# A change to a kernel

A Trainium2 kernel in raw Bass. Each change is traced through the code before it is run; then its result is given, and at the end why.

## The inputs

From the reference program:

~~~python
kernel_name = 'mk_prb_d1_jaxref_r8_d83dfd'
_drawn_inputs = setup_inputs
def setup_inputs(seed: int=0):
    np.random.seed(seed)
    _w = jnp.asarray
    def _L0_attn_setup():
        import jax, jax.numpy as jnp
        import numpy as np
        H = 32
        G = 8
        D = 128
        HID = 512
        THETA = 10000.0
        def _rope(x, pos):
            half = D // 2
            inv_freq = 1.0 / THETA ** (jnp.arange(0, half, dtype=jnp.float32) / half)
            ang = pos[:, None].astype(jnp.float32) * inv_freq[None, :]
            cos = jnp.cos(ang)[None, None]
            sin = jnp.sin(ang)[None, None]
            x1, x2 = (x[..., :half], x[..., half:])
            return jnp.concatenate([x1 * cos - x2 * sin, x1 * sin + x2 * cos], axis=-1)
        key = jax.random.key(seed)
        ks = jax.random.split(key, 9)
        s = 0.02
        return {'hidden_states': jax.random.normal(ks[0], (1, 256, HID), jnp.float32), 'Wq': jax.random.normal(ks[1], (HID, H * D), jnp.float32) * s, 'bq': jnp.zeros((H * D,), jnp.float32), 'Wk': jax.random.normal(ks[2], (HID, G * D), jnp.float32) * s, 'bk': jnp.zeros((G * D,), jnp.float32), 'Wv': jax.random.normal(ks[3], (HID, G * D), jnp.float32) * s, 'bv': jnp.zeros((G * D,), jnp.float32), 'Wo': jax.random.normal(ks[4], (H * D, HID), jnp.float32) * s, 'bo': jnp.zeros((HID,), jnp.float32)}
    _L0_attn_in = _L0_attn_setup()
    def _L0_ffn_setup():
        import jax, jax.numpy as jnp
        import numpy as np
        ALPHA = 32
        R = 16
        SCALING = ALPHA / R
        key = jax.random.key(seed)
        k1, k2, k3, k4 = jax.random.split(key, 4)
        B_, S, D = (4, 256, 512)
        H, r, O = (8, R, 512)
        x = jax.random.normal(k1, (B_, S, D), dtype=jnp.float32)
        A = jax.random.normal(k2, (H, r, D), dtype=jnp.float32) * 0.02
        Bm = jax.random.normal(k3, (H, O, r), dtype=jnp.float32) * 0.02
        Wr = jax.random.normal(k4, (H, D), dtype=jnp.float32) * 0.02
        br = jnp.zeros((H,), dtype=jnp.float32)
        return {'x': x, 'A': A, 'B': Bm, 'Wr': Wr, 'br': br}
    _L0_ffn_in = _L0_ffn_setup()
    _d = {'L0_attn_hidden_states': _L0_attn_in['hidden_states'], 'L0_attn_Wq': _L0_attn_in['Wq'], 'L0_attn_bq': _L0_attn_in['bq'], 'L0_attn_Wk': _L0_attn_in['Wk'], 'L0_attn_bk': _L0_attn_in['bk'], 'L0_attn_Wv': _L0_attn_in['Wv'], 'L0_attn_bv': _L0_attn_in['bv'], 'L0_attn_Wo': _L0_attn_in['Wo'], 'L0_attn_bo': _L0_attn_in['bo'], 'L0_ffn_A': _L0_ffn_in['A'], 'L0_ffn_B': _L0_ffn_in['B'], 'L0_ffn_Wr': _L0_ffn_in['Wr'], 'L0_ffn_br': _L0_ffn_in['br']}
    _x0 = _d['L0_attn_hidden_states']
    _d['L0_attn_hidden_states'] = jax.random.normal(jax.random.fold_in(jax.random.key(seed), 1), (1, 1024, 512), dtype=_x0.dtype)
    del _x0
    return _d
def setup_inputs(seed=0):
    import zlib
    import numpy as np
    out = dict(_drawn_inputs(seed))
    spreads = {'L0_attn_bq': (0.0, 0.8),
     'L0_attn_bk': (0.0, 0.8),
     'L0_attn_bv': (0.0, 0.1),
     'L0_attn_bo': (0.0, 0.1),
     'L0_ffn_br': (0.0, 0.1)}
    factors = {'L0_attn_Wq': 6.127, 'L0_attn_Wk': 5.973}
    for name, (base, spread) in spreads.items():
        noise = np.random.default_rng([zlib.crc32(name.encode()), seed]).standard_normal(out[name].shape)
        drawn = base * np.exp(spread * noise) if base else spread * noise
        out[name] = jnp.asarray(drawn.astype(out[name].dtype))
    for name, factor in factors.items():
        out[name] = (out[name] * factor).astype(out[name].dtype)
    return out
~~~

## The kernel

This version passes the check below. Parts that the changes do not touch are left out, as marked.

~~~python
from contextlib import ExitStack
import numpy as np
import concourse.bass as bass
from concourse import mybir
F32 = mybir.dt.float32
F32R = mybir.dt.float32r
ALU = mybir.AluOpType
ACT = mybir.ActivationFunctionType
AX = mybir.AxisListType
P = 128
S, HID = 1024, 512
H, G, D = 32, 8, 128
R = H // G
E, RANK = 8, 16
ER = E * RANK
KT = HID // P
NT = S // P
HALF = S // 2
BLOCKS = NT * (NT + 1) // 2
EPS = 1e-5
ROOT_SCALE = float(D) ** -0.25
FFN_SCALE = 2.0 * E
MASKED = -1e30
UNITS = 2 + R
K_UNIT, V_UNIT, Q_UNIT = 0, 1, 2
PAIR = 2
# ... lines 27 to 36 stand in the diff
def gap_job(ls, gap, final=False):
    gl, i = divmod(ls, NT)
    k, part = {(0, "A"): (0, 0), (0, "B"): (0, 1), (0, "C"): (1, 0),
               (1, "A"): (1, 1), (1, "B"): (2, 0), (1, "C"): (2, 1)}[i % 2, gap]
    c, unit = divmod(3 * (i // 2) + k, UNITS)
    job = (gl + c, 1 - c, unit)
    return None if final and job[0] >= PAIR else (job, part)
def ended_job(ls, gap, final=False):
    found = gap_job(ls, gap, final)
    return found[0] if found and found[1] == 1 else None
def v_turn(ls, final):
    gl, i = divmod(ls, NT)
    if i == V_TURN_STEPS[0]:
        job = (gl, 1)
    elif i == V_TURN_STEPS[1] and not (final and gl == PAIR - 1):
        job = (gl + 1, 0)
    else:
        return None
    return turn_local(ls, i, final) + 1, half_slot(*job), job
def job_index(it, gl, c, unit):
    return it * (2 * UNITS * PAIR) + 2 * UNITS * gl + UNITS * c + unit
def rope_index(it, gl, c, unit):
    return it * (2 * (UNITS - 1) * PAIR) + 2 * (UNITS - 1) * gl + (UNITS - 1) * c + max(0, unit - 1)
def staged(it, gl, c, unit):
# ... lines 61 to 67 stand in the diff
    return (it * PAIR + gl) * sum(half) + (half[0] if c else 0) + before - half[0]
def staged_job(it, ls, final):
    for gap in "AB":
        job = ended_job(ls, gap, final)
        if job and job[2] != V_UNIT and staged(it, *job):
            return job
# ... lines 74 to 76 left out
def turn_local(ls, t, final):
    gl, i = divmod(ls, NT)
    in_final = final and gl == PAIR - 1
    return gl * (BLOCKS + 2) + i * (i + 1) // 2 + t + (i > V_TURN_STEPS[0]) + (i > V_TURN_STEPS[1] and not in_final)
# ... lines 81 to 83 left out
    gl, i = divmod(ls, NT)
# ... lines 85 to 98 left out
    gl, i = divmod(ls, NT)
# ... lines 100 to 114 left out
def build(nc, x, wq, wk, wv, wo, biases, bo, cos_t, sin_t, aw, b_t, br, out):
    x_v = x.rearrange("a (n p) d -> p (a n) d", p=P)
    out_v = out.rearrange("a (n p) d -> p (a n) d", p=P)
    w_v = {K_UNIT: wk.rearrange("(k p) n -> p k n", p=P),
           V_UNIT: wv.rearrange("(k p) n -> p k n", p=P),
           Q_UNIT: wq.rearrange("(k p) n -> p k n", p=P)}
    aw_v = aw.rearrange("(k p) n -> p k n", p=P)
    with ExitStack() as ctx:
# ... lines 123 to 126 left out
        def sem(name):
            return ctx.enter_context(nc.semaphore(name))
        xT_hi = sb("xT_hi", [P, KT, S], F32R)
        xT_lo = sb("xT_lo", [P, KT, S], F32R)
# ... lines 131 to 136 left out
        w_hi = sb("w_hi", [P, UNITS, KT, D], F32R)
        w_lo = sb("w_lo", [P, UNITS, KT, D], F32R)
# ... lines 139 to 144 left out
        acc = sb("acc", [P, NT, HID])
# ... lines 146 to 148 left out
        rot = sb("rot", [P, 2, HALF])
        straight = sb("straight", [P, 2, HALF])
        vT = sb("vT", [P, HALF])
        ctx_hi = sb("ctx_hi", [P, R * P], F32R)
        ctx_lo = sb("ctx_lo", [P, R * P], F32R)
        bias_all = sb("bias_all", [P, G, UNITS])
        bias_now = sb("bias_now", [P, 2, UNITS])
# ... lines 156 to 161 left out
        mean_var = sb("mean_var", [P, NT, 2])
        std = sb("std", [P, NT])
        rstd = sb("rstd", [P, NT])
# ... lines 165 to 172 left out
        low = probs[:, 2, :].rearrange("p (n e) -> p n e", e=ER)
        bo_sb = probs[:, 3, HID:2 * HID]
        lowT = w_stage.rearrange("p s n t -> p (s n) t")
        bt_sb = vT[:, :]
        score_ps = [ps("score0", [P, S]), ps("score1", [P, S])]
        turn_ps = [ps("turn0", [P, HID]), ps("turn1", [P, HID])]
# ... lines 179 to 185 stand in the diff
        w_loaded = [sem("w_loaded0"), sem("w_loaded1")]
        wo_loaded = [sem("wo_loaded0"), sem("wo_loaded1")]
        out_stored = sem("out_stored")
        turned = sem("turned")
        scored = sem("scored")
        projected = sem("projected")
        block_summed = sem("block_summed")
        out_projected = sem("out_projected")
        gated_in = sem("gated_in")
# ... lines 195 to 198 left out
        v_taken = sem("v_taken")
        straight_set = sem("straight_set")
        swapped = sem("swapped")
# ... lines 202 to 206 left out
        turn_lo = sem("turn_lo")
# ... lines 208 to 213 left out
        cos_done = sem("cos_done")
        ctx_lo_done = sem("ctx_lo_done")
        acc_added = sem("acc_added")
        stats_done, mean_done, var_done, rstd_done = (sem(f"{x}_done") for x in ("stats", "mean", "var", "rstd"))
        xn_done = sem("xn_done")
        low_read = sem("low_read")
# ... lines 220 to 222 left out
        w_hi_done, w_split = sem("w_hi_done"), sem("w_split")
        wo_hi_done, wo_split = sem("wo_hi_done"), sem("wo_split")
        biases_set = sem("biases_set")
        bo_added = sem("bo_added")
        sin_done, rope_summed, rope_hi = sem("sin_done"), sem("rope_summed"), sem("rope_hi")
        roped = sem("roped")
# ... lines 229 to 234 stand in the diff
            h = unit - Q_UNIT
            return qT_hi[:, h, c * HALF:(c + 1) * HALF], qT_lo[:, h, c * HALF:(c + 1) * HALF]
        @block.sync
        def _(sp):
            def load_unit(g, u):
                view = w_v[min(u, Q_UNIT)]
                col = g * (R * D) + (u - Q_UNIT) * D if u >= Q_UNIT else g * D
                sp.dma_start(w_stage[:, u % 2], view[:, :, bass.ds(col, D)]).then_inc(w_loaded[u % 2], 16)
            def load_wo(g, h):
# ... lines 244 to 255 stand in the diff
                sp.wait_ge(w_split, u - 1)
                load_unit(0, u)
            for h in range(2, R):
                sp.wait_ge(wo_split, h - 1)
                load_wo(0, h)
            sp.wait_ge(turned, V_TURN + 1)
            sp.dma_start(bt_sb, b_t).then_inc(bt_loaded, 16)
            sp.wait_ge(ffn_out, NT)
            def one_pass(it, final):
                for gl in range(PAIR):
                    if final and gl == PAIR - 1:
                        break
                    for u in range(UNITS):
                        sp.wait_ge(w_split, it * (UNITS * PAIR) + UNITS * (gl + 1) + u - 1)
                        load_unit(it * PAIR + gl + 1, u)
                    for h in range(R):
                        sp.wait_ge(wo_split, it * (R * PAIR) + R * (gl + 1) + h - 1)
                        load_wo(it * PAIR + gl + 1, h)
            with sp.Fori(0, PASSES - 1) as it:
                one_pass(it, False)
            one_pass(PASSES - 1, True)
            for i in range(NT):
                sp.wait_ge(acc_added, NT + (G - 1) * NT + i + 1)
                sp.dma_start(out_v[:, i, :], acc[:, i, :]).then_inc(out_stored, 16)
            sp.wait_ge(out_stored, 16 * NT)
        @block.gpsimd
        def _(pool):
            def split_unit(it, gl, u):
                n = it * (UNITS * PAIR) + UNITS * gl + u
                pool.wait_ge(w_hi_done, n + 1)
                pool.tensor_tensor(w_lo[:, u], w_stage[:, u % 2], w_hi[:, u].bitcast(F32),
                                   ALU.subtract).then_inc(w_split, 1)
# ... lines 288 to 292 left out
            def rope(it, gl, c, unit, cos=False, sin=True):
                n = rope_index(it, gl, c, unit)
                b = rope_index(0, gl, c, unit) % 2
                hi, lo = split_dst(gl, c, unit)
                if sin:
                    pool.wait_ge(swapped, (n + 1) * 2)
                if cos:
                    pool.wait_ge(cos_done, n)
                    pool.tensor_tensor(straight[:, b], straight[:, b], cos_sb[:, c * HALF:(c + 1) * HALF],
                                       ALU.mult).then_inc(cos_done, 1)
                if sin:
                    pool.tensor_tensor(rot[:, b], rot[:, b], sin_sb[:, c * HALF:(c + 1) * HALF],
                                       ALU.mult).then_inc(sin_done, 1)
                pool.wait_ge(sin_done, n + 1)
                pool.wait_ge(cos_done, n + 1)
                pool.tensor_tensor(hi, straight[:, b], rot[:, b], ALU.add).then_inc(rope_hi, 1)
                pool.wait_ge(rope_hi, n + 1)
                pool.tensor_tensor(straight[:, b], straight[:, b], rot[:, b], ALU.add).then_inc(rope_summed, 1)
                pool.wait_ge(rope_summed, n + 1)
                pool.tensor_tensor(lo, straight[:, b], hi.bitcast(F32), ALU.subtract).then_inc(roped, 1)
            def set_biases(g, slot):
                pool.tensor_copy(bias_now[:, slot:slot + 1, :], bias_all[:, bass.ds(g, 1), :]).then_inc(biases_set, 1)
# ... lines 315 to 317 left out
            pool.affine_select(out=ident[:], in_=ident[:], compare_op=ALU.not_equal, fill=1.0, base=0,
                               pattern=[[-1, P]], channel_multiplier=1).then_inc(consts_done, 1)
            pool.affine_select(out=mask[:], in_=mask[:], compare_op=ALU.is_ge, fill=MASKED, base=0,
                               pattern=[[-1, P]], channel_multiplier=1).then_inc(consts_done, 1)
            pool.wait_ge(bias_loaded, 16)
            set_biases(0, 0)
            pool.wait_ge(bo_loaded, 16)
# ... lines 325 to 338 stand in the diff
                    gl, i = divmod(ls, NT)
                    in_final = final and gl == PAIR - 1
                    job = ended_job(ls, "C", final)
                    if job and job[2] != V_UNIT:
                        rope(it, *job)
                    if not in_final:
                        for u in SPLIT_UNITS.get(i, ()):
                            split_unit(it, gl + 1, u)
                        if i == 1:
                            set_biases(it * PAIR + gl + 1, (gl + 1) % 2)
                        if i in SPLIT_WO:
                            split_wo(it, gl + 1, SPLIT_WO[i])
                    if final and ls == STEPS - 1:
                        break
                    for gap in "AB":
                        job = ended_job(ls + 1, gap, final)
                        if job and job[2] != V_UNIT:
                            rope(it, *job, cos=(gap == "B"))
            with pool.Fori(0, PASSES - 1) as it:
                one_pass(it, False)
            one_pass(PASSES - 1, True)
        @block.scalar
        def _(act):
            def take_job(it, gl, c, unit, parts=(0, 1)):
# ... lines 363 to 382 stand in the diff
                b = rope_index(0, gl, c, unit) % 2
                m = D // 2
                to, frm = (slice(0, m), slice(m, D)) if part == 0 else (slice(m, D), slice(0, m))
                act.activation(rot[to, b, :], straight[frm, b, :], ACT.Copy).then_inc(swapped, 1)
            def exp_head(it, ls, h):
# ... lines 388 to 391 left out
                act.activation(probs[:, h, 0:w], score_ps[h % 2][:, b:b + w], ACT.Exp, bias=neg_max[:, h:h + 1],
                               accum_out=row_sum[:, h:h + 1]).then_inc(exps, 1)
            def v_turn_hi(it, u, slot):
                act.wait_ge(turned, it * (PAIR * (BLOCKS + 2)) + PRE_TURNS + u + 1)
                act.activation(v_hi[:, slot].rearrange("p b d -> p (b d)"), turn_ps[(PRE_TURNS + u) % 2][:, :],
# ... lines 397 to 403 left out
            act.dma_start(aw_sb[:], aw_v).then_inc(aw_loaded, 16)
            act.dma_start(bias_all[:], biases).then_inc(bias_loaded, 16)
            act.dma_start(br_sb[:], br.partition_broadcast(P)).then_inc(br_loaded, 16)
            act.dma_start(cos_sb[:], cos_t).then_inc(cos_loaded, 16)
            act.dma_start(sin_sb[:], sin_t).then_inc(sin_loaded, 16)
# ... lines 409 to 415 stand in the diff
                act.wait_ge(turned, u + 1)
                if n >= 2:
                    act.wait_ge(gated_in, n - 1)
                src = turn_ps[u % 2][:, :].rearrange("p (k t) -> p k t", k=KT)
# ... lines 420 to 432 stand in the diff
            act.activation(v_hi[:, 0].rearrange("p b d -> p (b d)"), turn_ps[V_TURN % 2][:, :],
                           ACT.Copy).then_inc(turn_hi, 1)
            take_x(6)
            take_job(0, 0, 0, Q_UNIT + 1)
            take_x(7)
            take_job(0, 0, 0, Q_UNIT + 2)
            act.wait_ge(gate_step, 3)
            act.activation(logits[:], logits[:], ACT.Exp).then_inc(gate_exp, 1)
            take_job(0, 0, 0, Q_UNIT + 3)
# ... lines 442 to 448 left out
            for part in range(2):
                swap_staged(0, *ended_job(0, "B"), part)
            def one_pass(it, final):
                for ls in range(STEPS):
                    gl, i = divmod(ls, NT)
                    in_final = final and gl == PAIR - 1
                    job = ended_job(ls, "C", final)
                    late_swap = staged_job(it, ls, final) if i > 0 else None
                    for t in range(i + 1):
                        u, p = turn_local(ls, t, final), block_local(ls, t)
                        act.wait_ge(turned, it * (PAIR * (BLOCKS + 2)) + PRE_TURNS + u + 1)
# ... lines 460 to 470 stand in the diff
                        v_turn_hi(it, v[0], v[1])
                    act.wait_ge(block_summed, it * (PAIR * BLOCKS) + block_local(ls, i) + 1 + PT_SLOTS)
                    act.activation(ctx_hi[:], ctx_ps[:, :], ACT.Copy).then_inc(ctx_hi_done, 1)
                    if final and ls == STEPS - 1:
                        break
                    act_norm = (ls + 1) % NT >= ACT_NORM
                    late = 1 in late_heads(ls + 1)
                    a_job, b_job = ended_job(ls + 1, "A", final), ended_job(ls + 1, "B", final)
# ... lines 479 to 490 left out
                    if b_job:
                        if b_job[2] == K_UNIT:
                            act.wait_ge(biases_set, it * PAIR + b_job[0] + 1)
                        take_job(it, *b_job)
                        if (ls + 1) % NT == 0:
                            for part in range(2):
                                swap_staged(it, *b_job, part)
# ... lines 498 to 501 left out
        def _(dve):
            def lo_part(out_lo, src_ps, hi):
                return dve.tensor_tensor(out_lo, src_ps, hi.bitcast(F32), ALU.subtract)
            def times_cos(it, gl, c, unit):
                n = rope_index(it, gl, c, unit)
                b = rope_index(0, gl, c, unit) % 2
                dve.wait_ge(swapped, (n + 1) * 2)
# ... lines 509 to 515 stand in the diff
                n = it * (STEPS * R) + ls * R + h
                w = (ls % NT + 1) * P
                dve.wait_ge(scored, n + 1)
                o = score_ps[h % 2][:, score_base(ls % NT):score_base(ls % NT) + w]
                dve.tensor_tensor(o[:, w - P:w], o[:, w - P:w], mask[:], ALU.add).then_inc(masked, 1)
                dve.wait_ge(masked, n + 1)
                dve.tensor_reduce(neg_max[:, h:h + 1], o, AX.X, ALU.max, negate=True).then_inc(max_done, 1)
            def invert(it, ls, h):
                n = it * (STEPS * R) + ls * R + h
                dve.wait_ge(exps, n + 1)
                dve.reciprocal(row_inv[:, h:h + 1], row_sum[:, h:h + 1]).then_inc(inv_done, 1)
# ... lines 527 to 539 left out
            def score_part(it, ls, final):
# ... lines 541 to 544 left out
                lo_part(ctx_lo[:], ctx_ps[:, :], ctx_hi[:]).then_inc(ctx_lo_done, 1)
# ... lines 546 to 554 left out
                a_job = ended_job(ls, "A", final)
                if act_norm:
                    row_max(it, ls, 3)
                if a_job and a_job[2] != V_UNIT and not staged(it, *a_job):
# ... lines 559 to 561 left out
                normalise(it, ls, 2)
                normalise(it, ls, 3)
            def unit_hi(it, gl, u):
                dve.wait_ge(w_loaded[u % 2], (it * (UNITS * PAIR // 2) + UNITS // 2 * gl + u // 2 + 1) * 16)
                dve.tensor_copy(w_hi[:, u], w_stage[:, u % 2]).then_inc(w_hi_done, 1)
            def rows_hi(it, gl, h):
# ... lines 568 to 584 stand in the diff
                    dve.wait_ge(turned, x_turn(n - 2) + 1)
                dve.tensor_scalar(xn[:, n % 2], acc[:, n, :], mean_var[:, n, 0:1], rstd[:, n:n + 1],
                                  ALU.subtract, ALU.mult).then_inc(xn_done, 1)
            def x_lo(n):
                u = x_turn(n)
                dve.wait_ge(turn_hi, u + 1)
                lo_part(xT_lo[:, :, n * P:(n + 1) * P],
                        turn_ps[u % 2][:, :].rearrange("p (k t) -> p k t", k=KT),
                        xT_hi[:, :, n * P:(n + 1) * P]).then_inc(turn_lo, 1)
            def take_low(n):
                dve.wait_ge(gated_in, n + 1)
                dve.tensor_copy(logits[:, n, :], score_ps[n % 2][:, ER:ER + E]).then_inc(low_read, 1)
                dve.tensor_copy(low[:, n, :], score_ps[n % 2][:, 0:ER]).then_inc(low_read, 1)
            def first_unit(u):
                unit_hi(0, 0, u)
                dve.wait_ge(w_hi_done, u + 1)
                dve.tensor_tensor(w_lo[:, u], w_stage[:, u % 2], w_hi[:, u].bitcast(F32),
                                  ALU.subtract).then_inc(w_split, 1)
            def first_rows(h):
                rows_hi(0, 0, h)
                dve.wait_ge(wo_hi_done, h + 1)
                dve.tensor_tensor(wo_lo[:, 0, h, :], wo_stage[:, h % 2, :], wo_hi[:, 0, h, :].bitcast(F32),
                                  ALU.subtract).then_inc(wo_split, 1)
            def first_rope(unit):
                times_cos(0, 0, 0, unit)
# ... lines 610 to 651 stand in the diff
            first_rows(1)
            first_rope(Q_UNIT + 2)
            take_low(6)
            take_low(7)
            dve.wait_ge(low_read, 2 * NT)
            dve.wait_ge(br_loaded, 16)
            dve.tensor_tensor(logits[:], logits[:], br_sb[:, None, :].to_broadcast([P, NT, E]), ALU.add)\
# ... lines 659 to 665 left out
            dve.tensor_reduce(gate_sum[:], logits[:], AX.X, ALU.add).then_inc(gate_step, 1)
            dve.wait_ge(gate_step, 4)
            dve.reciprocal(gate_inv[:], gate_sum[:]).then_inc(gate_step, 1)
# ... lines 669 to 678 left out
            def add_ffn(n):
                dve.wait_ge(ffn_out, n + 1)
                dve.wait_ge(bo_added, n + 1)
                dve.tensor_tensor(acc[:, n, :], ffn_ps[n % 3], acc[:, n, :], ALU.add).then_inc(acc_added, 1)
            first_rope(Q_UNIT + 3)
# ... lines 684 to 702 left out
            def v_turn_lo(it, u, slot):
                dve.wait_ge(turn_hi, it * (PAIR * (BLOCKS + 2)) + PRE_TURNS + u + 1)
                lo_part(v_lo[:, slot].rearrange("p b d -> p (b d)"), turn_ps[(PRE_TURNS + u) % 2][:, :],
                        v_hi[:, slot].rearrange("p b d -> p (b d)")).then_inc(turn_lo, 1)
            def add_output(it, ls):
                i = ls % NT
                dve.wait_ge(out_projected, it * STEPS + ls + 1)
                dve.tensor_tensor(acc[:, i, :], ctx_ps[:, :], acc[:, i, :], ALU.add).then_inc(acc_added, 1)
            def staged_cos(it, gl, c, unit):
                n = rope_index(it, gl, c, unit)
                b = rope_index(0, gl, c, unit) % 2
                dve.wait_ge(swapped, (n + 1) * 2)
# ... lines 715 to 726 stand in the diff
                for ls in range(STEPS):
                    gl, i = divmod(ls, NT)
                    in_final = final and gl == PAIR - 1
                    job = ended_job(ls, "C", final)
                    cos_job = staged_job(it, ls, final) if ended_job(ls, "A", final) else None
                    for t in range(i + 1):
                        u, p = turn_local(ls, t, final), block_local(ls, t)
# ... lines 734 to 744 stand in the diff
                        v_turn_lo(it, v[0], v[1])
                    if final and ls == STEPS - 1:
                        dve.wait_ge(ctx_hi_done, it * STEPS + ls + 1)
                        lo_part(ctx_lo[:], ctx_ps[:, :], ctx_hi[:]).then_inc(ctx_lo_done, 1)
                    else:
                        score_part(it, ls + 1, final)
# ... lines 751 to 755 left out
        def _(pe):
            def output(gl, heads):
                for h in heads:
                    w_h, w_l = wo_hi[:, gl % 2, h, :], wo_lo[:, gl % 2, h, :]
                    c_h, c_l = ctx_hi[:, h * P:(h + 1) * P], ctx_lo[:, h * P:(h + 1) * P]
                    pe.matmul(ctx_ps[:, :], c_h, w_h, start=(h == 0), stop=False)
                    pe.matmul(ctx_ps[:, :], c_h, w_l, start=False, stop=False)
                    last = pe.matmul(ctx_ps[:, :], c_l, w_h, start=False, stop=(h == R - 1))
                return last
# ... lines 765 to 783 stand in the diff
            def fill(it, ls, gap, final=False):
                found = gap_job(ls, gap, final)
                if found:
                    project(it, *found)
            def score(it, ls, h):
                gl, i = divmod(ls, NT)
                n = it * (STEPS * R) + ls * R + h
                if not (isinstance(n, int) and n < 2):
                    pe.wait_ge(exps, n - 1)
                if i % (NT // 2) == 0:
                    pe.wait_ge(roped, rope_index(it, gl, i // (NT // 2), Q_UNIT + h) + 1)
                q_hi, q_lo = qT_hi[:, h, i * P:(i + 1) * P], qT_lo[:, h, i * P:(i + 1) * P]
                base = score_base(i)
                for first, last_block in score_parts(i):
                    m = (last_block - first) * P
                    o = score_ps[h % 2][:, base + first * P:base + first * P + m]
                    k_hi, k_lo = (key_blocks(t, gl, first, last_block) for t in (kT_hi, kT_lo))
                    pe.matmul(o, q_hi, k_hi, start=True, stop=False)
                    pe.matmul(o, q_hi, k_lo, start=False, stop=False)
                    last = pe.matmul(o, q_lo, k_hi, start=False, stop=True)
                last.then_inc(scored, 1)
            def turn_v(u):
                for b in range(HALF // P):
                    last = pe.transpose(turn_ps[u % 2][:, b * P:(b + 1) * P], vT[:, b * P:(b + 1) * P], ident[:])
                last.then_inc(turned, 1)
            pe.wait_ge(consts_done, 1)
            pe.wait_ge(aw_loaded, 16)
            def gate_in(n):
                pe.wait_ge(xT_f_done, n + 1)
                if n >= 2:
                    pe.wait_ge(low_read, 2 * (n - 1))
                for k in range(KT):
                    last = pe.matmul(score_ps[n % 2][:, 0:ER + E], xT_f[:, n % 2, k, :], aw_sb[:, k, :],
                                     start=(k == 0), stop=(k == KT - 1))
                last.then_inc(gated_in, 1)
            def turn_x(n):
                u = x_turn(n)
                pe.wait_ge(xn_done, n + 1)
                if u >= 2:
                    pe.wait_ge(turn_lo, u - 1)
                for k in range(KT):
                    last = pe.transpose(turn_ps[u % 2][:, k * P:(k + 1) * P], xn[:, n % 2, k * P:(k + 1) * P],
                                        ident[:])
                    if n == 0 and k < PT_SLOTS:
                        last.then_inc(block_summed, 1)
                last.then_inc(turned, 1)
# ... lines 830 to 834 left out
            gate_in(0)
            turn_x(2)
            gate_in(1)
            turn_x(3)
            pe.wait_ge(turn_lo, 4)
            first_job(K_UNIT)
            gate_in(2)
            turn_x(4)
            first_job(V_UNIT)
            gate_in(3)
            turn_x(5)
            first_job(Q_UNIT)
            pe.wait_ge(v_taken, 1)
            pe.wait_ge(turn_lo, V_TURN - 1)
            turn_v(V_TURN)
            gate_in(4)
            turn_x(6)
# ... lines 852 to 861 stand in the diff
                if n % 4 == 3:
                    last.then_inc(low_turned, 1)
            def ffn(n):
                if n == 0:
                    pe.wait_ge(bt_loaded, 16)
                    pe.wait_ge(lowT_done, 1)
                if n == 2:
                    pe.wait_ge(lowT_done, 2)
# ... lines 870 to 881 stand in the diff
            ffn(4)
            ffn(5)
            score(0, 0, 3)
            ffn(6)
            ffn(7)
            fill(0, 0, "B")
            def one_pass(it, final):
                for ls in range(STEPS):
                    gl, i = divmod(ls, NT)
                    in_final = final and gl == PAIR - 1
                    turns = it * (PAIR * (BLOCKS + 2)) + PRE_TURNS
                    def turn(t, heads=range(R)):
                        u = turn_local(ls, t, final)
                        if heads[0] == 0:
                            pe.wait_ge(turn_lo, turns + u - 1)
                        if t == 2 and has_rest(ls):
                            pe.wait_ge(rest_done, rest_index(it, ls) + 1)
                        for h in heads:
                            last = pe.transpose(turn_ps[(PRE_TURNS + u) % 2][:, h * P:(h + 1) * P],
                                                probs[:, h, t * P:(t + 1) * P], ident[:])
                        if heads[-1] == R - 1:
                            last.then_inc(turned, 1)
# ... lines 904 to 910 left out
                    fill(it, ls, "C", final)
                    last_step = final and ls == STEPS - 1
                    v = v_turn(ls, final)
                    for t in range(i + 1):
                        if t == i and v:
                            pe.wait_ge(v_taken, v_index(it, *v[2]) + 1)
                            pe.wait_ge(turn_lo, turns + v[0] - 1)
                            turn_v(PRE_TURNS + v[0])
                        if t == i and not last_step:
                            score(it, ls + 1, 0)
# ... lines 921 to 925 left out
                        pe.wait_ge(turn_lo, turns + u + 1)
                        slot, b = half_slot(gl, t // (NT // 2)), t % (NT // 2)
                        pe.matmul(ctx_ps[:, :], v_hi[:, slot, b, :], pT_hi[:, p % PT_SLOTS, :],
                                  start=(t == 0), stop=False)
                        pe.matmul(ctx_ps[:, :], v_lo[:, slot, b, :], pT_hi[:, p % PT_SLOTS, :],
                                  start=False, stop=False)
                        last = pe.matmul(ctx_ps[:, :], v_hi[:, slot, b, :], pT_lo[:, p % PT_SLOTS, :],
                                         start=False, stop=(t == i))
                        last.then_inc(block_summed, 1)
                    if not last_step:
                        score(it, ls + 1, 1)
                        fill(it, ls + 1, "A", final)
                        score(it, ls + 1, 2)
# ... lines 939 to 942 left out
                    if not last_step:
                        score(it, ls + 1, 3)
                        if i % 2 == 1:
                            fill(it, ls + 1, "B", final)
                    output(gl, (1, 2, 3)).then_inc(out_projected, 1)
                    if i % 2 == 0:
                        fill(it, ls + 1, "B", final)
# ... lines 950 to 952 left out
def rope_tables():
# ... lines 954 to 956 left out
    cos, sin = ((ROOT_SCALE * f(ang)).astype(np.float32) for f in (np.cos, np.sin))
    return np.concatenate([cos, cos]), np.concatenate([-sin, sin])
# ... lines 959 to 983 left out
~~~

## The check

Each version is built for the chip and then run in the instruction-level simulator with its race detector on. The run must end, and the outputs must be finite and agree with the reference within bounds. A version can fail by a data race, a semaphore race, a deadlock, NaN or inf, wrong values, a read of memory that it has not written, or a refusal by the build. The simulator fills memory that was never written with NaN and refuses most reads of bytes that still belong to an earlier tile.

## Change 1, to the kernel above

~~~diff
--- before.py
+++ after.py
@@ -27,10 +27,14 @@
 PASSES = G // PAIR
 STEPS = PAIR * NT
 PT_SLOTS = 3
+X_TILES = 2
 PRE_TURNS = NT + 1
 V_TURN = 6
 V_TURN_STEPS = (1, 5)
 CTX_EARLY = 6
+SWAP_FROM = 0
+C_TAKE = 1
+ROWS_BLOCK = 2
 ACT_NORM = 4
 SPLIT_UNITS = {2: (0, 1), 3: (2, 3), 4: (4, 5)}
 SPLIT_WO = {4: 0, 5: 1, 6: 2, 7: 3}
@@ -61,7 +65,7 @@
     ahead = isinstance(it, int) and it == 0 and gl == 0 and c == 0
     return not ahead and staged_local(c, unit)
 def staged_local(c, unit):
-    return unit in (K_UNIT, Q_UNIT + 1) or (c == 0 and unit == Q_UNIT + 2)
+    return unit in (K_UNIT, Q_UNIT + 1)
 def staged_index(it, gl, c, unit):
     half = [sum(staged_local(j, u) for u in range(UNITS)) for j in range(2)]
     before = sum(staged_local(c, u) for u in range(unit))
@@ -179,7 +183,7 @@
         ctx_ps = ps("ctx", [P, HID])
         proj_ps = ps("proj", [P, HALF])
         ffn_ps = [ctx_ps[:, :], score_ps[0][:, HID:S], score_ps[1][:, HID:S]]
-        x_loaded = [sem("x_loaded0"), sem("x_loaded1")]
+        x_loaded = [sem(f"x_loaded{c}") for c in range(NT // X_TILES)]
         aw_loaded, bias_loaded, br_loaded = sem("aw_loaded"), sem("bias_loaded"), sem("br_loaded")
         cos_loaded, sin_loaded = sem("cos_loaded"), sem("sin_loaded")
         bt_loaded, bo_loaded = sem("bt_loaded"), sem("bo_loaded")
@@ -229,6 +233,9 @@
         block = ctx.enter_context(nc.Block())
         def probs_sem(ls, h):
             return late_probs_done if h in late_heads(ls) else probs_done
+        def job_ps(it, gl, c, unit):
+            ahead = isinstance(it, int) and it == 0 and gl == 0 and c == 0
+            return ctx_ps if ahead and unit % 2 == 1 else proj_ps
         def split_dst(gl, c, unit):
             if unit == K_UNIT:
                 return kT_hi[:, half_slot(gl, c), :], kT_lo[:, half_slot(gl, c), :]
@@ -244,12 +251,14 @@
                 sp.dma_start(wo_stage[:, h % 2, :], wo[bass.ds(g * (R * D) + h * D, D), :])\
                     .then_inc(wo_loaded[h % 2], 16)
             def load_x(c):
-                sp.dma_start(acc[:, c * NT // 2:(c + 1) * NT // 2, :],
-                             x_v[:, c * NT // 2:(c + 1) * NT // 2, :]).then_inc(x_loaded[c], 16)
+                tiles = slice(c * X_TILES, (c + 1) * X_TILES)
+                sp.dma_start(acc[:, tiles, :], x_v[:, tiles, :]).then_inc(x_loaded[c], 16)
             load_x(0)
+            load_x(1)
             load_unit(0, 0)
             load_unit(0, 1)
-            load_x(1)
+            load_x(2)
+            load_x(3)
             load_wo(0, 0)
             load_wo(0, 1)
             for u in range(2, UNITS):
@@ -325,14 +334,24 @@
             def add_bo(n):
                 pool.wait_ge(xn_done, n + 1)
                 pool.tensor_tensor(acc[:, n, :], acc[:, n, :], bo_sb, ALU.add).then_inc(bo_added, 1)
-            for n in range(4):
-                add_bo(n)
+            add_bo(0)
+            split_unit(0, 0, 2)
+            add_bo(1)
+            split_unit(0, 0, 3)
             pool.wait_ge(cos_loaded, 16)
             pool.wait_ge(sin_loaded, 16)
-            for n, u in enumerate((K_UNIT, *range(Q_UNIT, UNITS))):
-                rope(0, 0, 0, u, sin=False)
-                if 4 + n < NT:
-                    add_bo(4 + n)
+            rope(0, 0, 0, K_UNIT, sin=False)
+            split_unit(0, 0, 4)
+            rope(0, 0, 0, Q_UNIT, sin=False)
+            split_unit(0, 0, 5)
+            rope(0, 0, 0, Q_UNIT + 1, sin=False)
+            add_bo(2)
+            add_bo(3)
+            rope(0, 0, 0, Q_UNIT + 2, sin=False)
+            add_bo(4)
+            rope(0, 0, 0, Q_UNIT + 3, sin=False)
+            for n in range(5, NT):
+                add_bo(n)
             rope(0, *ended_job(0, "B"), cos=True)
             def one_pass(it, final):
                 for ls in range(STEPS):
@@ -363,20 +382,21 @@
                 if 0 in parts:
                     act.wait_ge(projected, job_index(it, gl, c, unit) + 1)
                 bias = bias_now[:, gl % 2, unit:unit + 1]
+                src = job_ps(it, gl, c, unit)
                 if unit == V_UNIT:
-                    act.activation(vT[:, :], proj_ps[:, :], ACT.Identity, bias=bias).then_inc(v_taken, 1)
+                    act.activation(vT[:, :], src[:, :], ACT.Identity, bias=bias).then_inc(v_taken, 1)
                     return
                 n = rope_index(it, gl, c, unit)
                 b = rope_index(0, gl, c, unit) % 2
                 if 0 in parts and not (isinstance(n, int) and n < 2):
                     act.wait_ge(roped, n - 1)
                 if staged(it, gl, c, unit):
-                    act.activation(straight[:, b, :], proj_ps[:, :], ACT.Identity, bias=bias).then_inc(straight_set, 1)
+                    act.activation(straight[:, b, :], src[:, :], ACT.Identity, bias=bias).then_inc(straight_set, 1)
                     return
                 m = D // 2
                 for part in parts:
                     to, frm = (slice(0, m), slice(m, D)) if part == 0 else (slice(m, D), slice(0, m))
-                    act.activation(rot[to, b, :], proj_ps[frm, :], ACT.Identity, bias=bias[frm]).then_inc(swapped, 1)
+                    act.activation(rot[to, b, :], src[frm, :], ACT.Identity, bias=bias[frm]).then_inc(swapped, 1)
             def swap_staged(it, gl, c, unit, part):
                 if part == 0:
                     act.wait_ge(straight_set, staged_index(it, gl, c, unit) + 1)
@@ -409,7 +429,7 @@
             act.dma_start(bo_sb, bo.partition_broadcast(P)).then_inc(bo_loaded, 16)
             def take_std(c):
                 act.wait_ge(var_done, c + 1)
-                tiles = slice(c * NT // 2, (c + 1) * NT // 2)
+                tiles = slice(c * X_TILES, (c + 1) * X_TILES)
                 act.activation(std[:, tiles], std[:, tiles], ACT.Sqrt).then_inc(std_done, 1)
             def take_x(n):
                 u = x_turn(n)
@@ -420,13 +440,17 @@
                 act.activation(xT_f[:, n % 2], src, ACT.Copy).then_inc(xT_f_done, 1)
                 act.activation(xT_hi[:, :, n * P:(n + 1) * P], src, ACT.Copy).then_inc(turn_hi, 1)
             take_std(0)
-            for n in range(4):
-                take_x(n)
+            take_x(0)
             take_std(1)
+            take_x(1)
+            take_x(2)
+            take_x(3)
+            take_std(2)
             act.wait_ge(biases_set, 1)
             take_job(0, 0, 0, K_UNIT)
             take_x(4)
             take_job(0, 0, 0, V_UNIT)
+            take_std(3)
             take_x(5)
             take_job(0, 0, 0, Q_UNIT)
             act.wait_ge(turned, V_TURN + 1)
@@ -460,11 +484,12 @@
                         act.wait_ge(block_summed, it * (PAIR * BLOCKS) + p + 1)
                         act.activation(pT_hi[:, p % PT_SLOTS, :], turn_ps[(PRE_TURNS + u) % 2][:, :],
                                        ACT.Copy).then_inc(turn_hi, 1)
-                        if late_swap and t < 2:
-                            swap_staged(it, *late_swap, t)
-                        if job and t == min(i, 2):
+                        for part in range(2 if late_swap else 0):
+                            if t == min(i, SWAP_FROM + part):
+                                swap_staged(it, *late_swap, part)
+                        if job and t == min(i, C_TAKE):
                             take_job(it, *job, parts=(0,))
-                        if job and t == min(i, 3) and job[2] != V_UNIT:
+                        if job and t == min(i, C_TAKE + 1) and job[2] != V_UNIT:
                             take_job(it, *job, parts=(1,))
                     v = v_turn(ls, final)
                     if v:
@@ -509,7 +534,7 @@
                 if not (isinstance(n, int) and n < 2):
                     dve.wait_ge(roped, n - 1)
                     dve.wait_ge(cos_done, n)
-                dve.scalar_tensor_tensor(straight[:, b], proj_ps[:, :], bias_now[:, gl % 2, unit:unit + 1],
+                dve.scalar_tensor_tensor(straight[:, b], job_ps(it, gl, c, unit)[:, :], bias_now[:, gl % 2, unit:unit + 1],
                                          cos_sb[:, c * HALF:(c + 1) * HALF], ALU.add, ALU.mult)\
                     .then_inc(cos_done, 1)
             def row_max(it, ls, h):
@@ -568,17 +593,20 @@
                 dve.wait_ge(wo_loaded[h % 2], (it * (R * PAIR // 2) + R // 2 * gl + h // 2 + 1) * 16)
                 dve.tensor_copy(wo_hi[:, gl % 2, h, :], wo_stage[:, h % 2, :]).then_inc(wo_hi_done, 1)
             def stats_of(c):
-                tiles = slice(c * NT // 2, (c + 1) * NT // 2)
+                tiles = range(c * X_TILES, (c + 1) * X_TILES)
                 dve.wait_ge(x_loaded[c], 16)
-                for n in range(c * NT // 2, (c + 1) * NT // 2):
+                for n in tiles:
                     dve.bn_stats(stats[:, n, :], acc[:, n, :]).then_inc(stats_done, 1)
-                for n in range(c * NT // 2, (c + 1) * NT // 2):
+                for n in tiles:
                     dve.wait_ge(stats_done, n + 1)
                     dve.bn_aggr(mean_var[:, n, :], stats[:, n, :]).then_inc(mean_done, 1)
-                dve.wait_ge(mean_done, (c + 1) * NT // 2)
-                dve.tensor_scalar(std[:, tiles], mean_var[:, tiles, 1], EPS, None, ALU.add).then_inc(var_done, 1)
+                dve.wait_ge(mean_done, tiles.stop)
+                cols = slice(tiles.start, tiles.stop)
+                dve.tensor_scalar(std[:, cols], mean_var[:, cols, 1], EPS, None, ALU.add).then_inc(var_done, 1)
+            def invert_std(c):
+                cols = slice(c * X_TILES, (c + 1) * X_TILES)
                 dve.wait_ge(std_done, c + 1)
-                dve.reciprocal(rstd[:, tiles], std[:, tiles]).then_inc(rstd_done, 1)
+                dve.reciprocal(rstd[:, cols], std[:, cols]).then_inc(rstd_done, 1)
                 dve.wait_ge(rstd_done, c + 1)
             def normal_x(n):
                 if n >= 2:
@@ -610,42 +638,48 @@
                 b = rope_index(0, 0, 0, unit) % 2
                 dve.tensor_tensor(rot[:, b], rot[:, b], sin_sb[:, 0:HALF], ALU.mult).then_inc(sin_done, 1)
             stats_of(0)
+            invert_std(0)
             normal_x(0)
             normal_x(1)
+            stats_of(1)
             first_unit(0)
+            invert_std(1)
+            normal_x(2)
             x_lo(0)
-            normal_x(2)
+            normal_x(3)
             x_lo(1)
-            normal_x(3)
+            take_low(0)
+            stats_of(2)
             first_unit(1)
-            take_low(0)
             x_lo(2)
             take_low(1)
+            invert_std(2)
             x_lo(3)
-            stats_of(1)
             normal_x(4)
             normal_x(5)
-            first_unit(2)
-            take_low(2)
+            unit_hi(0, 0, 2)
             dve.wait_ge(cos_loaded, 16)
             dve.wait_ge(sin_loaded, 16)
             dve.wait_ge(biases_set, 1)
             first_rope(K_UNIT)
+            take_low(2)
+            stats_of(3)
             x_lo(4)
+            unit_hi(0, 0, 3)
+            invert_std(3)
             normal_x(6)
-            first_unit(3)
             take_low(3)
             x_lo(5)
-            normal_x(7)
-            first_unit(4)
             first_rope(Q_UNIT)
             dve.wait_ge(turn_hi, V_TURN + 1)
             lo_part(v_lo[:, 0].rearrange("p b d -> p (b d)"), turn_ps[V_TURN % 2][:, :],
                     v_hi[:, 0].rearrange("p b d -> p (b d)")).then_inc(turn_lo, 1)
+            unit_hi(0, 0, 4)
+            normal_x(7)
             take_low(4)
             x_lo(6)
-            first_unit(5)
             first_rope(Q_UNIT + 1)
+            unit_hi(0, 0, 5)
             take_low(5)
             x_lo(7)
             first_rows(0)
@@ -715,12 +749,13 @@
                 dve.wait_ge(cos_done, n)
                 dve.tensor_tensor(straight[:, b], straight[:, b], cos_sb[:, c * HALF:(c + 1) * HALF],
                                   ALU.mult).then_inc(cos_done, 1)
-            def next_weights(it, ls):
+            def next_weights(it, ls, t):
                 gl, i = divmod(ls, NT)
-                for u in SPLIT_UNITS.get(i, ()):
-                    dve.wait_ge(projected, job_index(it, gl, 1, u) + 1)
-                    unit_hi(it, gl + 1, u)
-                if i in SPLIT_WO:
+                for n, u in enumerate(SPLIT_UNITS.get(i, ())):
+                    if t == (1, i)[n]:
+                        dve.wait_ge(projected, job_index(it, gl, 1, u) + 1)
+                        unit_hi(it, gl + 1, u)
+                if i in SPLIT_WO and t == ROWS_BLOCK:
                     dve.wait_ge(out_projected, it * STEPS + ls)
                     rows_hi(it, gl + 1, SPLIT_WO[i])
             def one_pass(it, final):
@@ -734,11 +769,11 @@
                         dve.wait_ge(turn_hi, it * (PAIR * (BLOCKS + 2)) + PRE_TURNS + u + 1)
                         lo_part(pT_lo[:, p % PT_SLOTS, :], turn_ps[(PRE_TURNS + u) % 2][:, :],
                                 pT_hi[:, p % PT_SLOTS, :]).then_inc(turn_lo, 1)
-                        if t == 1 and not in_final:
-                            next_weights(it, ls)
+                        if not in_final:
+                            next_weights(it, ls, t)
                         if cos_job and t == 2:
                             staged_cos(it, *cos_job)
-                        if job and t == min(i, 4) and job[2] != V_UNIT:
+                        if job and t == min(i, C_TAKE + 2) and job[2] != V_UNIT:
                             times_cos(it, *job)
                     v = v_turn(ls, final)
                     if v:
@@ -765,19 +800,25 @@
             def project(it, job, part):
                 gl, c, unit = job
                 if part == 0:
-                    if unit == V_UNIT + 1:
+                    if isinstance(it, int) and it == 0 and gl == 0 and c == 0:
+                        if unit == V_UNIT + 2:
+                            pe.wait_ge(v_taken, 1)
+                        elif unit >= 2:
+                            pe.wait_ge(cos_done, max(1, unit - 2))
+                    elif unit == V_UNIT + 1:
                         pe.wait_ge(v_taken, v_index(it, gl, c) + 1)
                     elif unit > 0 and staged(it, gl, c, unit - 1):
                         pe.wait_ge(straight_set, staged_index(it, gl, c, unit - 1) + 1)
-                    elif not (isinstance(it, int) and it == 0 and gl == 0 and c == 0 and unit == 0):
+                    else:
                         pe.wait_ge(cos_done, rope_index(it, gl, c, unit) + (unit == V_UNIT))
                     if c == 0:
                         pe.wait_ge(w_split, it * (UNITS * PAIR) + UNITS * gl + unit + 1)
                 cols = slice(c * HALF, (c + 1) * HALF)
+                o = job_ps(it, gl, c, unit)
                 for k in (range(KT // 2) if part == 0 else range(KT // 2, KT)):
-                    pe.matmul(proj_ps[:, :], w_hi[:, unit, k, :], xT_hi[:, k, cols], start=(k == 0), stop=False)
-                    pe.matmul(proj_ps[:, :], w_hi[:, unit, k, :], xT_lo[:, k, cols], start=False, stop=False)
-                    last = pe.matmul(proj_ps[:, :], w_lo[:, unit, k, :], xT_hi[:, k, cols],
+                    pe.matmul(o[:, :], w_hi[:, unit, k, :], xT_hi[:, k, cols], start=(k == 0), stop=False)
+                    pe.matmul(o[:, :], w_hi[:, unit, k, :], xT_lo[:, k, cols], start=False, stop=False)
+                    last = pe.matmul(o[:, :], w_lo[:, unit, k, :], xT_hi[:, k, cols],
                                      start=False, stop=(k == KT - 1))
                 if part == 1:
                     last.then_inc(projected, 1)
@@ -852,10 +893,15 @@
             first_job(Q_UNIT + 1)
             gate_in(5)
             turn_x(7)
+            gate_in(6)
             first_job(Q_UNIT + 2)
-            gate_in(6)
             gate_in(7)
             first_job(Q_UNIT + 3)
+            pe.wait_ge(low_read, 2 * NT)
+            score(0, 0, 0)
+            score(0, 0, 1)
+            pe.wait_ge(turn_lo, PRE_TURNS)
+            fill(0, 0, "A")
             pe.wait_ge(gate_step, 8)
             for n in range(NT):
                 last = pe.transpose(score_ps[n // 4][:, HID + n % 4 * P:HID + (n % 4 + 1) * P], low[:, n, :], ident[:])
@@ -870,12 +916,9 @@
                 if n >= 3:
                     pe.wait_ge(acc_added, n - 2)
                 pe.matmul(ffn_ps[n % 3], lowT[:, n, :], bt_sb, start=True, stop=True).then_inc(ffn_out, 1)
-            score(0, 0, 0)
+            pe.wait_ge(cos_done, UNITS - 1)
             ffn(0)
             ffn(1)
-            score(0, 0, 1)
-            pe.wait_ge(turn_lo, PRE_TURNS)
-            fill(0, 0, "A")
             ffn(2)
             ffn(3)
             score(0, 0, 2)
~~~

### Trace

**Step 1, hunks in order.**
- Constants: X_TILES=2, SWAP_FROM=0, C_TAKE=1, ROWS_BLOCK=2.
- `staged_local`: Q_UNIT+2 with c=0 is no longer staged; touches `straight_set` counts.
- `x_loaded`: four semaphores, two tiles each; `load_x` order changes.
- `job_ps`: the first six jobs alternate `proj_ps` and `ctx_ps`.
- Pool prologue: `split_unit` 2..5 moves here; `add_bo` is spread out.
- ACT: `src` replaces `proj_ps`; `take_std` has four chunks; swap and C-take blocks are parametrised.
- DVE: `times_cos` source, `stats_of`/`invert_std` split, prologue reordered, `next_weights` spread by t, C cos at min(i,3).
- PE: waits of `project`, its destination, gate_in(6) earlier, scores 0/1 and fill A ahead of the low transposes, a cos_done wait before ffn(0).

**Step 2, staging.** Is the index still dense? `half` becomes [2,2] (K and Q_UNIT+1). For (0,0,1,K): 0+2+0-2=0, and for (0,0,1,Q_UNIT+1) it is 1; (0,1,0,K) gives 4+0+0-2=2. Dense, in job order.
Who now takes Q_UNIT+2 with c=0? It has sequence index 10, so i=7, k=1, ending in gap A. In `score_part` the branch `a_job[2] != V_UNIT and not staged(it, *a_job)` now covers it; Pool ropes gap A with cos=False, so exactly one cos increment comes from DVE. `cos_job` needs an ended A and a staged job: odd steps end A, and their B is part 0, so it is always None. The count stays one per rope. The next project (unit 5) falls to `else` and waits cos_done ≥ rope_index, base+4, which includes this cos. The ACT lines for a_job are left out; c=1 already used an unstaged Q_UNIT+2 at i=3. At i=7 `row_max(it, ls, 3)` precedes the cos; PE issues score 3 before fill B, so no circle shows.

**Step 3, the two projection banks.** Both are [P,512] fp32, one bank each. Users: K proj, V ctx, Q0 proj, Q1 ctx, Q2 proj, Q3 ctx.
- unit 0 and 1: no wait; no printed line before them writes either bank.
- unit 2: `max(1, unit - 2)` = 1, K's cos. `times_cos` waits `swapped, (n + 1) * 2` first, so ACT's two reads are also over.
- unit 3: `v_taken` 1, V's only reader of ctx.
- unit 4: cos_done 2, Q0. unit 5: cos_done 3, Q1.

Could another increment meet these? Pool's first cos increment waits `cos_done, n` with n=5, so values 1..5 are DVE's in order. Fill A then waits cos_done 5, past Q2's reads of proj. ffn(0) writes ctx after `cos_done, UNITS - 1` = 5, Q3's last read.
Does `job_ps` agree across engines? All callers pass integer 0,0,0; loop jobs with c=0 have gl≥1, so they use proj. The DVE and ACT operands remain PSUM plus SBUF scalars, one PSUM tensor each.

**Step 4, weight splits between engines.** SP loads unit u after w_split u-1: unit 2 after 1, unit 4 after 3 (Pool's split of unit 2), unit 5 after 4. Pool's split waits `w_hi_done, n + 1`, which DVE's `unit_hi` gives. DVE produces w_split 1 and 2 and only then unit_hi(2), so Pool's third increment cannot come early. PE waits w_split unit+1.
`lowT` aliases `w_stage`: could it be written while Pool still reads unit 5? PE passed w_split 6 in first_job(Q_UNIT+3), before the transposes that feed `lowT`. Ordered.

**Step 5, layer norm chunks.** Chunk c covers columns 2c,2c+1; `tiles.stop` = 2,4,6,8 matches mean_done. normal_x(2),(3) follow invert_std(1), 4 and 5 follow invert_std(2), 6 and 7 follow invert_std(3). No unwritten rstd is read.

**Step 6, prologue for circular waits.** DVE invert_std(1) needs ACT take_x(0), which needs turned 1 and normal_x(0): done. invert_std(2) needs take_x(3): turned 4, with turn_x(3) wanting xn_done 4 and turn_lo 2, both earlier on DVE; gated_in 2 wants xT_f_done 2 only.
first_rope(K) needs turn_lo 4: x_lo(3) is earlier. x_lo(4) needs take_x(4), gated_in 3; gate_in(2) wants low_read 2. invert_std(3) needs take_job(V): projected 2, w_split 2, no later DVE work; var_done 4 comes from stats_of(3) just before.
first_rope(Q0) needs w_split 3: Pool did add_bo(0) and split 2. unit_hi(4) needs SP unit 4, after w_split 3. Pool blocks at split 4 until then, with rope K done; first_rope(Q1) needs roped 1 only. normal_x(7) needs turned 6. gate_in(6) wants low_read 10, take_low(4), and xT_f_done 7; both precede. gate_in(7) wants 12, take_low(5), which needs gated_in 6 from gate_in(5), earlier on PE. first_rope(Q2) wants roped 2: rope Q0 sits before split 5. Everything advances.

**Step 7, scores ahead of the gates.** score(0,0,0) writes the first 128 columns from `score_base(0)`, a definition left out. `low_read, 2 * NT` frees both logits regions. h=0 wants roped 2, h=1 roped 3. Transposes and ffn write columns HID:S, the second bank; in the old order ffn(1) followed the unread score 0, which points to base in the first bank.
probs heads 0 and 1 may be written earlier; `low` is head 2 and `bo_sb` head 3. Head 2's score still follows the transposes.
Fill A now stands before the transposes and waits cos_done 5. Would DVE wait for `low_turned` before first_rope(Q_UNIT+3)? Lines 659-665 and 669-678 are left out. The printed neighbours are gate_step work, and PE's wait for gate_step 8 is met by that chain; nothing printed shows such a wait. ACT takes Q3 after gate_step 3 and one Exp, with no PE dependency beyond projected.

**Step 8, add_bo.** add_bo 5..7 follows rope Q3, whose sin comes from first_rope(Q3). add_ffn waits `bo_added, n + 1`, and first_rope(Q3) comes before any add_ffn call. No circle.

**Step 9, loop placements.** next_weights: i=2 gives t=1,2; i=3 t=1,3; i=4 t=1,4; each t exists once. Rows at t=2 for i=4..7 exist. At i=4 rows come before unit 5; SP issued wo 0 after unit 5's load, which needed only the split of unit 3 (i=3). Pool's split 5 then split_wo just runs later.
Projected waits: unit 5 of c=1 ends in i=3 gap C, before i=4.
C take: i=1 gives part 0, part 1 and cos all at t=1; i≥3 gives t=1, 2, 3. PE's fill C precedes the block loop. take_job's roped n-1 for Q3 is Q1's rope, swapped one step earlier. `late_swap` is even i≥2: t=0 and 1, as before.

**Step 10, weighing.** The riskiest new access is PE's reuse of `ctx_ps` for projections; `pe.wait_ge(cos_done, max(1, unit - 2))`, `v_taken` and `cos_done, UNITS - 1` close it. What remains is the unseen gate and lowT code against the earlier fill A, which would be a hang. The forecast is a pass.

Verdict before the run: it passes the check (chance of passing: 83 in 100).

### Result

The version passed the check.

## Why change 1 passed

A near version failed with a data race:

~~~text
PsumBankConflict: PSUM bank conflict (core 0): DVE READ(score0) and the earlier PE WRITE(score0) both use PSUM bank 0, partitions 0-31, and nothing orders them: the earlier instruction is PE instruction #143 and engine DVE is only synchronized with PE instructions through #124.
Prior Instruction I-4998 :  PE Matmult out=[dt.float32@score0_set:[[1024, 128], [1, 256]]] in=[dt.float32r@kT_hi_set:[[1536, 128], [1, 256]], dt.float32r@qT_lo_set:[[4096, 128], [1, 128]]] start_tensor_calc=False stop_tensor_calc=True tile_size=(128, 128) tile_position=(0, 0)  update:S[scored]++1
[cut]
~~~

From that version to this one:

~~~diff
--- before.py
+++ after.py
@@ -898,4 +898,5 @@
             gate_in(7)
             first_job(Q_UNIT + 3)
+            pe.wait_ge(low_read, 2 * NT)
             score(0, 0, 0)
             score(0, 0, 1)
~~~

The weakest place is the early `score(0, 0, 0)` and `score(0, 0, 1)`. They write `score_ps[0]` and `score_ps[1]`, whose first columns hold the gate results that DVE copies in `take_low`: `score_ps[n % 2][:, ER:ER + E]` and `score_ps[n % 2][:, 0:ER]`. In the kernel before the change the first score came after `pe.wait_ge(gate_step, 8)`, and DVE's gate steps follow `dve.wait_ge(low_read, 2 * NT)`, so every `take_low` was over. The change moves the scores above that wait.

`pe.wait_ge(low_read, 2 * NT)` replaces it. It cannot block for ever: `gate_in(7)` is issued earlier on PE, and `take_low(6)` and `take_low(7)` need nothing from PE after it.

The near version differs by this line alone. Its message names I-4998, a matmul with `update:S[scored]++1`, writing PSUM bank 0, against a DVE read of `score0`; DVE is synchronized with PE only through #124, and the write is #143. The read is likely `take_low(6)`.

The deciding rule is in the PSUM page of the Trainium skill: two engines must not use one bank and quadrant at once, so a semaphore must order them. The message applies it.

On a chip. No chip run of this version is shown, and a pass in the simulator leaves that open.

The trace in hindsight. The forecast was right. Step 7 decided it: "`low_read, 2 * NT` frees both logits regions" names the line whose absence gave the near version's conflict. Step 7 is false in "writes the first 128 columns": I-4998 shows an output of 256 columns, in bank 0, which also confirms its guess about the left-out `score_base`. Step 2 rested on left-out lines for the single DVE cos, and step 7 for the absence of a `low_turned` wait before `first_rope(Q_UNIT + 3)`; the pass settles both for the simulator. Step 10 ranked the reuse of `ctx_ps` as riskiest; the near version broke at the score banks.

To carry over. When PE work that writes a PSUM bank is moved above a semaphore wait, list which accesses of that bank by other engines the old wait covered, and check that a new wait that covers those accesses stands before the moved write.
